# A change to a kernel

A Trainium2 kernel in Tile for eight cores. Each change is traced through the code before it is run; then its result is given, and at the end why.

## The kernel

This version passes the check below.

~~~python
import concourse.bass as bass
from concourse import mybir
from concourse.kernels.custom_comms.operand import get_peer_info
from concourse.libnrt import PhysicalAddress, logical_to_physical_core_id
BF = mybir.dt.bfloat16
F32 = mybir.dt.float32
ALU = mybir.AluOpType
ACT = mybir.ActivationFunctionType
ET = mybir.EngineType
PS = bass.MemoryType.PSUM
EC = [(0, 112), (112, 112), (224, 96)]
N_KB = 8
SHIFT = 32.0
def input_shard_spec():
    return {
        "x": ("core_a", ("core_b", "hbm"), None),
        "ctx_768": ("core_a", None, None),
    }
def kernel(tc, ins, outs):
    nc = tc.nc
    out = outs[0]
    x, ctx = ins["x"], ins["ctx_768"]
    ctx0 = ctx[0, :, :]
    with (
        tc.tile_pool(name="const", bufs=1) as cp,
        tc.tile_pool(name="work", bufs=1) as wp,
        tc.tile_pool(name="pt", bufs=14) as ptp,
        tc.manual_schedule(),
    ):
        x_sb = cp.tile([128, 320], BF, name="x_sb")
        tok = cp.tile([128, 192], BF, name="tok")
        wq0 = cp.tile([112, 3, 320], BF, name="wq0")
        wkd = cp.tile([96, 2, 320], BF, name="wkd")
        wk0 = cp.tile([96, 2, 320], BF, name="wk0")
        wvd = cp.tile([96, 2, 320], BF, name="wvd")
        wv0 = cp.tile([96, 2, 320], BF, name="wv0")
        wout = cp.tile([80, 4, 320], BF, name="wout")
        ctx_sb = cp.tile([128, N_KB, 192], BF, name="ctx_sb")
        wk1 = cp.tile([96, 2, 384], BF, name="wk1")
        wq1 = cp.tile([112, 3, 384], BF, name="wq1")
        wv1 = cp.tile([96, 2, 320], BF, name="wv1")
        wo = cp.tile([128, 3, 320], BF, name="wo")
        b0 = cp.tile([128, 320], BF, name="b0")
        sel0 = cp.tile([128, 128], BF, name="sel0")
        v_sb = cp.tile([128, N_KB, 20, 17], BF, name="v_sb")
        kbd = cp.tile([80, 4, 2, 48], BF, name="kbd")
        vbd = cp.tile([80, 4, 2, 48], BF, name="vbd")
        def rows(eng, t, w):
            eng.dma_start(out=t[:, 0:2, 0:320], in_=w[0:224, :].rearrange("(c p) e -> p c e", p=112))
            eng.dma_start(out=t[0:96, 2, 0:320], in_=w[224:320, :])
        def dcs(eng, t, w):
            eng.dma_start(out=t[:, :, 0:320], in_=w[:, :].rearrange("(c p) e -> p c e", p=96))
        zero = cp.tile([128, 512], BF, name="zero")
        ones = cp.tile([128, 128], BF, name="ones")
        ident = cp.tile([128, 128], BF, name="ident")
        nc.vector.memset(zero[:], 0.0)
        nc.vector.memset(tok[64:128, :], 0.0)
        nc.vector.memset(tok[32:64, :], 0.0)
        nc.vector.memset(b0[:], 0.0)
        nc.sync.dma_start(out=x_sb[:], in_=x[0, :, :])
        nc.gpsimd.memset(ident[:], 1.0)
        nc.gpsimd.affine_select(out=ident[:], in_=ident[:], compare_op=ALU.is_equal, fill=0.0, base=0,
                                pattern=[[-1, 128]], channel_multiplier=1)
        nc.scalar.dma_start(out=tok[0:32, :], in_=ctx0[0:32, :])
        nc.scalar.dma_start(out=tok[32:48, :], in_=ctx0[1008:1024, :])
        rows(nc.sync, wq0, ins["L0_xattn_w_q"])
        dcs(nc.scalar, wkd, ins["L0_xattn_w_k_dis"])
        nc.scalar.preload_act_table_set("natural_log_exp_and_others")
        dcs(nc.sync, wk0, ins["L0_xattn_w_k"])
        dcs(nc.sync, wvd, ins["L0_xattn_w_v_dis"])
        dcs(nc.sync, wv0, ins["L0_xattn_w_v"])
        nc.sync.dma_start(out=wout[:], in_=ins["L0_xattn_w_out"][:, :].rearrange("(c p) e -> p c e", p=80))
        nc.sync.dma_start(out=ctx_sb[:], in_=ctx0.rearrange("(p b) c -> p b c", b=N_KB))
        dcs(nc.sync, wk1, ins["L1_xattn_Wk"])
        rows(nc.sync, wq1, ins["L1_xattn_Wq"])
        dcs(nc.sync, wv1, ins["L1_xattn_Wv"])
        mpar = cp.tile([80, 2], F32, name="mpar")
        nc.gpsimd.memset(mpar[:], 1.0)
        nc.gpsimd.affine_select(out=mpar[:, 1:2], in_=mpar[:, 1:2], compare_op=ALU.is_ge, fill=0.0, base=-40,
                                pattern=[[0, 1]], channel_multiplier=1)
        nc.gpsimd.affine_select(out=mpar[:, 0:1], in_=mpar[:, 0:1], compare_op=ALU.is_ge, fill=0.0, base=39,
                                pattern=[[0, 1]], channel_multiplier=-1)
        b16 = cp.tile([96, 6], BF, name="b16")
        nc.gpsimd.memset(b16[:], 2.0)
        nc.gpsimd.memset(b16[:, 2:3], 1.0)
        nc.gpsimd.memset(b16[:, 5:6], 1.0)
        nc.gpsimd.affine_select(out=b16[:], in_=b16[:], compare_op=ALU.is_ge, fill=0.0, base=0,
                                pattern=[[-16, 6]], channel_multiplier=1)
        nc.gpsimd.affine_select(out=b16[:], in_=b16[:], compare_op=ALU.is_ge, fill=0.0, base=15,
                                pattern=[[16, 6]], channel_multiplier=-1)
        mq = cp.tile([128, 8], F32, name="mq")
        nc.gpsimd.memset(mq[:], 1.0)
        nc.gpsimd.affine_select(out=mq[:], in_=mq[:], compare_op=ALU.is_ge, fill=0.0, base=0,
                                pattern=[[-16, 8]], channel_multiplier=1)
        nc.gpsimd.affine_select(out=mq[:], in_=mq[:], compare_op=ALU.is_ge, fill=0.0, base=15,
                                pattern=[[16, 8]], channel_multiplier=-1)
        nc.gpsimd.dma_start(out=b0[0:1, :], in_=ins["L0_xattn_b_out"][:].unsqueeze(0))
        nc.gpsimd.dma_start(out=b0[1:2, :], in_=ins["L1_xattn_bo"][:].unsqueeze(0))
        w1o = ins["L1_xattn_Wo"]
        nc.gpsimd.dma_start(out=wo[0:64, 0, :], in_=w1o[0:64, :])
        nc.gpsimd.dma_start(out=wo[:, 1:3, :], in_=w1o[64:320, :].rearrange("(c p) e -> p c e", p=128))
        nc.vector.memset(kbd[:], 0.0)
        nc.vector.memset(ones[:], 1.0)
        nc.vector.memset(sel0[:], 0.0)
        nc.vector.memset(sel0[0:1, :], 1.0)
        nc.vector.memset(wk1[:, :, 320:384], 0.0)
        nc.vector.memset(wq1[:, :, 320:384], 0.0)
        nc.vector.memset(v_sb[:, :, :, 16:17], 1.0)
        xt = wp.tile([112, 3, 128], BF, name="xt")
        tokT = wp.tile([96, 2, 3, 16], BF, name="tokT")
        qt = wp.tile([80, 4, 128], BF, name="qt")
        e0t = wp.tile([96, 4, 128], BF, name="e0t")
        r0 = wp.tile([128, 4, 6], BF, name="r0")
        r16 = wp.tile([128, 4, 6, 16], BF, name="r16")
        p0 = wp.tile([96, 4, 128], BF, name="p0")
        vw = wp.tile([96, 4, 320], BF, name="vw")
        ctxT = wp.tile([96, 2, 1024], BF, name="ctxT")
        kt = wp.tile([128, 3, 1024], BF, name="kt")
        x1t = wp.tile([112, 3, 128], BF, name="x1t")
        qbd = wp.tile([128, 5, 4, 128], BF, name="qbd")
        x1b = wp.tile([128, 320], F32, name="x1b")
        def k1_mm(ps, m, h):
            for c in range(2):
                nc.tensor.matmul(ps[:], lhsT=wk1[:, c, m * 128:(m + 1) * 128],
                                 rhs=ctxT[:, c, h * 512:(h + 1) * 512], start=c == 0, stop=c == 1)
        def q1_mm(ps, m):
            for j, (e0, n) in enumerate(EC):
                nc.tensor.matmul(ps[:, 0:128], lhsT=wq1[0:n, j, m * 128:(m + 1) * 128], rhs=x1t[0:n, j, :],
                                 start=j == 0, stop=j == 2)
        def qbd_half(eng, ps, g, j0):
            hh = g % 2
            if eng is nc.scalar:
                for j in (j0, j0 + 1):
                    nc.scalar.mul(qbd[:, g, j, :], ps[:, 0:128], mq[:, hh * 4 + j:hh * 4 + j + 1])
            else:
                eng.tensor_tensor(qbd[:, g, j0:j0 + 2, :], ps[:, 0:128].unsqueeze(1).broadcast_to([128, 2, 128]),
                                  mq[:, hh * 4 + j0:hh * 4 + j0 + 2].unsqueeze(2).broadcast_to([128, 2, 128]),
                                  op=ALU.mult)
        def ctx_tr(ps, h):
            for i in range(4):
                for c in range(2):
                    nc.tensor.transpose(ps[:, c, i, :], ctx_sb[:, 4 * h + i, c * 96:(c + 1) * 96], ident[:])
        with tc.tile_pool(name="psF", bufs=8, space=PS) as psF:
            def bank(shape, dt=F32):
                return psF.tile(shape, dt, name="f", tag="f")
            junk = bank([128, 512])
            def warm(n, cols=512):
                for _ in range(n):
                    nc.tensor.matmul(junk[:, 0:cols], lhsT=zero[:, 0:128], rhs=zero[:, 0:cols], start=True, stop=True)
            warm(4)
            xps = [bank([112, 2, 128], BF), bank([96, 1, 128], BF)]
            for j, (e0, n) in enumerate(EC):
                nc.tensor.transpose(xps[j // 2][0:n, j % 2, :], x_sb[:, e0:e0 + n], ident[:])
            nc.vector.tensor_copy(xt[:, 0:2, :], xps[0][:])
            nc.scalar.copy(xt[0:96, 2, :], xps[1][:, 0, :])
            warm(3, 256)
            def q0_half(hf):
                qps = bank([80, 2, 128])
                for i in range(2):
                    m = 2 * hf + i
                    for j, (e0, n) in enumerate(EC):
                        nc.tensor.matmul(qps[:, i, :], lhsT=wq0[0:n, j, m * 80:(m + 1) * 80], rhs=xt[0:n, j, :],
                                         start=j == 0, stop=j == 2)
                if hf == 0:
                    nc.scalar.copy(qt[:, 0:2, :], qps[:])
                else:
                    nc.vector.tensor_copy(qt[:, 2:4, :], qps[:])
            q0_half(0)
            tps = bank([96, 2, 128], BF)
            for c in range(2):
                nc.tensor.transpose(tps[:, c, :], tok[:, c * 96:(c + 1) * 96], ident[:])
            nc.vector.tensor_copy(tokT[:], tps[:, :, 0:48].rearrange("p c (s t) -> p c s t", t=16))
            q0_half(1)
            def tok_proj(wdis, wan, ms):
                ps = bank([80, 2, 3, 16])
                for w, ts in ((wdis, slice(0, 3, 2)), (wan, slice(1, 2))):
                    for i, m in enumerate(ms):
                        for c in range(2):
                            nc.tensor.matmul(ps[:, i, ts, :], lhsT=w[:, c, m * 80:(m + 1) * 80],
                                             rhs=tokT[:, c, ts, :], start=c == 0, stop=c == 1)
                return ps
            def spread(eng, bd, hf, ps):
                ms = slice(2 * hf, 2 * hf + 2)
                ps = ps[:].rearrange("p m s t -> p m (s t)")
                if eng is nc.scalar:
                    nc.scalar.copy(bd[0:40, ms, 0, :], ps[0:40])
                    nc.scalar.mul(bd[:, ms, 1, :], ps, mpar[:, 1:2])
                else:
                    eng.tensor_tensor(bd[:, ms, :, :], ps.unsqueeze(2).broadcast_to([80, 2, 2, 48]),
                                      mpar[:].unsqueeze(1).unsqueeze(3).broadcast_to([80, 2, 2, 48]), op=ALU.mult)
            spread(nc.vector, kbd, 0, tok_proj(wkd, wk0, (0, 1)))
            spread(nc.scalar, kbd, 1, tok_proj(wkd, wk0, (2, 3)))
            vps = [tok_proj(wvd, wv0, (0, 1)), tok_proj(wvd, wv0, (2, 3))]
            for hf in range(2):
                spread(nc.vector, vbd, hf, vps[hf])
            for hf in range(2):
                s = bank([96, 2, 128])
                for i in range(2):
                    m = 2 * hf + i
                    nc.tensor.matmul(s[:, i, :], lhsT=kbd[:, m, :, :], rhs=qt[:, m, :], start=True, stop=True)
                nc.scalar.activation(e0t[:, 2 * hf:2 * hf + 2, :], s[:], ACT.Exp, scale=float(40 ** -0.5))
            def ctx_tr(h, c, eng):
                cps = bank([96, 4, 128], BF)
                for i in range(4):
                    nc.tensor.transpose(cps[:, i, :], ctx_sb[:, 4 * h + i, c * 96:(c + 1) * 96], ident[:])
                (nc.scalar.copy if eng is nc.scalar else eng.tensor_copy)(ctxT[:, c, 512 * h:512 * h + 512], cps[:])
            def vw_block(m):
                ps = bank([96, 320])
                nc.tensor.matmul(ps[:], lhsT=vbd[:, m, :, :], rhs=wout[:, m, :], start=True, stop=True)
                nc.scalar.copy(vw[:, m, :], ps[:])
            def l_half(hf):
                l = bank([128, 2, 6])
                for i in range(2):
                    nc.tensor.matmul(l[:, i, :], lhsT=e0t[:, 2 * hf + i, :], rhs=b16[:], start=True, stop=True)
                with nc.allow_low_precision("bf16 softmax normaliser"):
                    nc.vector.reciprocal(r0[:, 2 * hf:2 * hf + 2, :], l[:])
                nc.vector.tensor_copy(r16[:, 2 * hf:2 * hf + 2, :, :],
                                      r0[:, 2 * hf:2 * hf + 2, :].unsqueeze(3).broadcast_to([128, 2, 6, 16]))
            vw_block(0)
            ctx_tr(0, 0, nc.vector)
            l_half(0)
            l_half(1)
            vw_block(1)
            x1ps = [bank([112, 2, 128]), bank([96, 1, 128])]
            def x1_mm(lhs, rhs, first=False, last=False):
                for j, (e0, n) in enumerate(EC):
                    nc.tensor.matmul(x1ps[j // 2][0:n, j % 2, :], lhsT=lhs(e0, n), rhs=rhs, start=first and j != 1,
                                     stop=last and j != 0, skip_group_check=True)
            for hf in range(2):
                rb = bank([96, 2, 128])
                for i in range(2):
                    nc.tensor.matmul(rb[:, i, :], lhsT=r16[:, 2 * hf + i, :, :], rhs=ident[:], start=True, stop=True)
                nc.vector.tensor_tensor(p0[:, 2 * hf:2 * hf + 2, :], e0t[:, 2 * hf:2 * hf + 2, :], rb[:], op=ALU.mult)
            vw_block(2)
            vw_block(3)
            x1_mm(lambda e0, n: x_sb[:, e0:e0 + n], ident[:], first=True)
            x1_mm(lambda e0, n: b0[:, e0:e0 + n], sel0[:])
            ctx_tr(0, 1, nc.scalar)
            for m in range(4):
                x1_mm(lambda e0, n: vw[:, m, e0:e0 + n], p0[:, m, :], last=m == 3)
            kp = bank([128, 512])
            k1_mm(kp, 0, 0)
            nc.vector.tensor_copy(x1t[:, 0:2, :], x1ps[0][:])
            nc.scalar.copy(x1t[0:96, 2, :], x1ps[1][:, 0, :])
            nc.scalar.copy(kt[:, 0, 0:512], kp[:])
            q1 = [bank([128, 128]), bank([128, 128])]
            q1_mm(q1[0], 0)
            q1_mm(q1[1], 0)
            qbd_half(nc.vector, q1[0], 0, 0)
            qbd_half(nc.scalar, q1[1], 0, 2)
        with tc.tile_pool(name="psS", bufs=2, space=PS, reuse_waits="tile") as psS:
            psX = tc.tile_pool(name="psX", bufs=2, space=PS, reuse_waits="tile")
            pools = [psX.__enter__()]
            def mbank(shape, dt=F32):
                return pools[-1].tile(shape, dt, name="m", tag="m")
            def ctx_half(c):
                ps = mbank([96, 4, 128], BF)
                for i in range(4):
                    nc.tensor.transpose(ps[:, i, :], ctx_sb[:, 4 + i, c * 96:(c + 1) * 96], ident[:])
                nc.vector.tensor_copy(ctxT[:, c, 512:1024], ps[:])
            def k_half(m, h):
                ps = mbank([128, 512])
                k1_mm(ps, m, h)
                nc.vector.tensor_copy(kt[:, m, h * 512:(h + 1) * 512], ps[:])
            def v_block(kb, eng):
                ps = mbank([128, 320])
                for c in range(2):
                    nc.tensor.matmul(ps[:], lhsT=ctxT[:, c, kb * 128:(kb + 1) * 128], rhs=wv1[:, c, :],
                                     start=c == 0, stop=c == 1)
                eng.tensor_copy(v_sb[:, kb, :, 0:16], ps[:].rearrange("p (h d) -> p h d", d=16))
            def q_chunk(m, gs):
                ps = mbank([128, 128])
                q1_mm(ps, m)
                for g in gs:
                    qbd_half(nc.vector, ps, g, 0)
                    qbd_half(nc.vector, ps, g, 2)
            def residual():
                ps = mbank([128, 320])
                nc.tensor.matmul(ps[:], lhsT=ident[:], rhs=x_sb[:], start=True, stop=False)
                nc.tensor.matmul(ps[:], lhsT=ones[:], rhs=b0[:], start=False, stop=False)
                for m in range(4):
                    nc.tensor.matmul(ps[:], lhsT=p0[:, m, :], rhs=vw[:, m, :], start=False, stop=m == 3)
                nc.vector.tensor_copy(x1b[:], ps[:])
            V, G = nc.vector, nc.vector
            side = [
                [lambda: ctx_half(0), lambda: ctx_half(1), lambda: k_half(0, 1)],
                [lambda: q_chunk(0, (1,)), lambda: v_block(0, G), lambda: v_block(1, V)],
                [lambda: v_block(2, G), lambda: v_block(3, V), lambda: v_block(4, G), lambda: v_block(5, V)],
                [lambda: v_block(6, G), lambda: v_block(7, V), lambda: k_half(1, 0)],
                [lambda: q_chunk(1, (2, 3)), lambda: k_half(1, 1)],
                [lambda: residual()],
                [lambda: q_chunk(2, (4,))],
                [lambda: k_half(2, 0), lambda: k_half(2, 1)],
            ]
            units = [(g, kb) for g in range(5) for kb in range(N_KB)]
            o_bf = wp.tile([128, 20, 16], BF, name="o_bf")
            rl = wp.tile([128, 20], F32, name="rl")
            ot = wp.tile([128, 3, 128], BF, name="ot")
            och = [(0, 64), (64, 128), (192, 128)]
            o = None
            def finish_group(g):
                hs = slice(4 * g, 4 * g + 4)
                nc.vector.reciprocal(rl[:, hs], o[:, hs, 16])
                nc.vector.tensor_tensor(o_bf[:, hs, :], o[:, hs, 0:16],
                                        rl[:, hs].unsqueeze(2).broadcast_to([128, 4, 16]), op=ALU.mult)
                ch = {0: 0, 2: 1, 4: 2}.get(g)
                if ch is not None:
                    c0, n = och[ch]
                    t = mbank([128, 128], BF)
                    nc.tensor.transpose(t[0:n, :], o_bf[:].rearrange("p h d -> p (h d)")[:, c0:c0 + n], ident[:])
                    nc.vector.tensor_copy(ot[0:n, ch, :], t[0:n, :])
            def pv(tile_units, p):
                nonlocal o
                if o is None:
                    psX.__exit__(None, None, None)
                    psO = tc.tile_pool(name="psO", bufs=1, space=PS, reuse_waits="tile")
                    o = psO.__enter__().tile([128, 20, 17], F32, name="o")
                    psM = tc.tile_pool(name="psM", bufs=1, space=PS, reuse_waits="tile")
                    pools[:] = [psO, psM, psM.__enter__()]
                for i, (g, kb) in enumerate(tile_units):
                    for j in range(4):
                        nc.tensor.matmul(o[:, 4 * g + j, :], lhsT=p[:, i, j, :], rhs=v_sb[:, kb, 4 * g + j, :],
                                         start=g == 0 and kb == 0 and j == 0, stop=kb == 7 and j == 3,
                                         skip_group_check=True)
                    if kb == N_KB - 1:
                        finish_group(g)
            sizes = [1] + [3] * 13
            pend = []
            pos = 0
            for t, n in enumerate(sizes):
                us = units[pos:pos + n]
                pos += n
                s = psS.tile([128, 3, 4, 128], F32, name="s", tag="s")
                for i, (g, kb) in enumerate(us):
                    nc.tensor.matmul(s[:, i, :, :], lhsT=kt[:, g // 2, kb * 128:(kb + 1) * 128], rhs=qbd[:, g, :, :],
                                     start=True, stop=True)
                p = ptp.tile([128, 3, 4, 128], BF, name="p")
                nc.scalar.activation(p[:, 0:n, :, :], s[:, 0:n, :, :], ACT.Exp, scale=0.25, bias=-SHIFT)
                pend.append((us, p))
                for f in side[t] if t < len(side) else ():
                    f()
                while len(pend) > (1 if t > 7 else 9 - t if t > 4 else 9):
                    pv(*pend.pop(0))
            while pend:
                pv(*pend.pop(0))
            fin = mbank([128, 320])
            for ch, (c0, n) in enumerate(och):
                nc.tensor.matmul(fin[:], lhsT=ot[0:n, ch, :], rhs=wo[0:n, ch, :], start=ch == 0, stop=ch == 2)
            mine = wp.tile([128, 320], BF, name="mine")
            nc.vector.tensor_tensor(mine[:], fin[:], x1b[:], op=ALU.add)
            pools[1].__exit__(None, None, None)
            pools[0].__exit__(None, None, None)
        every = wp.tile([128, 8, 320], BF, name="every")
        nc.gpsimd.memset(every[:], 0.0)
        out_v = out.rearrange("b (r p) e -> p (b r) e", p=128)
        with tc.collective(replica_groups=[list(range(8))], shared_outs=[every[:]], sems=1) as cc:
            for arm in tc.SwitchCoreId([ET.Pool], n=128):
                rank = arm.logical % 8
                root = arm.logical - rank
                def pa_of(r):
                    return PhysicalAddress.from_phys(
                        logical_to_physical_core_id(root + r, arm.node_id_4, trn_type="TRN2"), node_id=arm.node_id_4)
                if rank == 0:
                    cc.wait_entry_barrier(synchronizes=[every[:]])
                    inc = sum(bin(get_peer_info(pa_of(r), arm.pa).peer_dma_mask).count("1") for r in range(1, 8))
                    cc.wait_inc(cc.sems[0], inc, acquire=[every[:]])
                else:
                    peer = get_peer_info(arm.pa, pa_of(0))
                    cc.remote_dma(every[:, rank, :], mine[:], remote_sem=cc.sems[0], pid=peer.peer_pid,
                                  routing_id=peer.peer_routing_id, dma_engine_mask=peer.peer_dma_mask)
        nc.sync.dma_start(out=out_v[:, 0, :], in_=mine[:])
        nc.scalar.dma_start(out=out_v[:, 1:8, :], in_=every[:, 1:8, :])
~~~

## The check

Each version is built for the chip and then run in the instruction-level simulator with its race detector on. The run must end, and the outputs must be finite and agree with the reference within bounds. A version can fail by a data race, a semaphore race, a deadlock, NaN or inf, wrong values, a read of memory that it has not written, or a refusal by the build. The simulator fills memory that was never written with NaN and refuses most reads of bytes that still belong to an earlier tile. Tile gives a tile its slot at its first write; tiles of one tag take their slots in the order in which the code first writes them, while other ready work may be reordered; a deadlock over slots is found when the kernel is built. The race detector takes semaphore waits and drains, with what follows from them, as order. Queue order serves between TensorE's matmuls and transposes, except in the row-tile case below; on another engine it does not order a compute instruction's write after an earlier compute instruction's read, whatever the distance. It also counts as data races, when nothing orders them, two engines on one PSUM bank and 32-partition quadrant, reads included; two matmuls from different row tiles of one tiling mode into one bank and quadrant; and two Pool instructions in which different Q7 cores both read or both write the same 16 partitions, the cores being counted from each operand's start partition. A wait on an engine's compute instruction covers its earlier compute instructions. Most reads of SBUF or PSUM bytes last written under another tensor's name are refused, padding included.

## Change 1, to the kernel above

~~~diff
--- before.py
+++ after.py
@@ -57,16 +57,16 @@
         nc.vector.memset(tok[64:128, :], 0.0)
         nc.vector.memset(tok[32:64, :], 0.0)
         nc.vector.memset(b0[:], 0.0)
+        nc.scalar.preload_act_table_set("natural_log_exp_and_others")
         nc.sync.dma_start(out=x_sb[:], in_=x[0, :, :])
+        nc.gpsimd.dma_start(out=tok[0:32, :], in_=ctx0[0:32, :])
+        nc.gpsimd.dma_start(out=tok[32:48, :], in_=ctx0[1008:1024, :])
         nc.gpsimd.memset(ident[:], 1.0)
         nc.gpsimd.affine_select(out=ident[:], in_=ident[:], compare_op=ALU.is_equal, fill=0.0, base=0,
                                 pattern=[[-1, 128]], channel_multiplier=1)
-        nc.scalar.dma_start(out=tok[0:32, :], in_=ctx0[0:32, :])
-        nc.scalar.dma_start(out=tok[32:48, :], in_=ctx0[1008:1024, :])
         rows(nc.sync, wq0, ins["L0_xattn_w_q"])
         dcs(nc.scalar, wkd, ins["L0_xattn_w_k_dis"])
-        nc.scalar.preload_act_table_set("natural_log_exp_and_others")
-        dcs(nc.sync, wk0, ins["L0_xattn_w_k"])
+        dcs(nc.scalar, wk0, ins["L0_xattn_w_k"])
         dcs(nc.sync, wvd, ins["L0_xattn_w_v_dis"])
         dcs(nc.sync, wv0, ins["L0_xattn_w_v"])
         nc.sync.dma_start(out=wout[:], in_=ins["L0_xattn_w_out"][:, :].rearrange("(c p) e -> p c e", p=80))
@@ -127,19 +127,6 @@
             for j, (e0, n) in enumerate(EC):
                 nc.tensor.matmul(ps[:, 0:128], lhsT=wq1[0:n, j, m * 128:(m + 1) * 128], rhs=x1t[0:n, j, :],
                                  start=j == 0, stop=j == 2)
-        def qbd_half(eng, ps, g, j0):
-            hh = g % 2
-            if eng is nc.scalar:
-                for j in (j0, j0 + 1):
-                    nc.scalar.mul(qbd[:, g, j, :], ps[:, 0:128], mq[:, hh * 4 + j:hh * 4 + j + 1])
-            else:
-                eng.tensor_tensor(qbd[:, g, j0:j0 + 2, :], ps[:, 0:128].unsqueeze(1).broadcast_to([128, 2, 128]),
-                                  mq[:, hh * 4 + j0:hh * 4 + j0 + 2].unsqueeze(2).broadcast_to([128, 2, 128]),
-                                  op=ALU.mult)
-        def ctx_tr(ps, h):
-            for i in range(4):
-                for c in range(2):
-                    nc.tensor.transpose(ps[:, c, i, :], ctx_sb[:, 4 * h + i, c * 96:(c + 1) * 96], ident[:])
         with tc.tile_pool(name="psF", bufs=8, space=PS) as psF:
             def bank(shape, dt=F32):
                 return psF.tile(shape, dt, name="f", tag="f")
@@ -153,7 +140,7 @@
                 nc.tensor.transpose(xps[j // 2][0:n, j % 2, :], x_sb[:, e0:e0 + n], ident[:])
             nc.vector.tensor_copy(xt[:, 0:2, :], xps[0][:])
             nc.scalar.copy(xt[0:96, 2, :], xps[1][:, 0, :])
-            warm(3, 256)
+            warm(5, 128)
             def q0_half(hf):
                 qps = bank([80, 2, 128])
                 for i in range(2):
@@ -216,26 +203,29 @@
                     nc.vector.reciprocal(r0[:, 2 * hf:2 * hf + 2, :], l[:])
                 nc.vector.tensor_copy(r16[:, 2 * hf:2 * hf + 2, :, :],
                                       r0[:, 2 * hf:2 * hf + 2, :].unsqueeze(3).broadcast_to([128, 2, 6, 16]))
-            vw_block(0)
-            ctx_tr(0, 0, nc.vector)
-            l_half(0)
-            l_half(1)
-            vw_block(1)
             x1ps = [bank([112, 2, 128]), bank([96, 1, 128])]
             def x1_mm(lhs, rhs, first=False, last=False):
                 for j, (e0, n) in enumerate(EC):
                     nc.tensor.matmul(x1ps[j // 2][0:n, j % 2, :], lhsT=lhs(e0, n), rhs=rhs, start=first and j != 1,
                                      stop=last and j != 0, skip_group_check=True)
+            x1_mm(lambda e0, n: x_sb[:, e0:e0 + n], ident[:], first=True)
+            x1_mm(lambda e0, n: b0[:, e0:e0 + n], sel0[:])
+            l_half(0)
+            vw_block(0)
+            l_half(1)
+            vw_block(1)
             for hf in range(2):
                 rb = bank([96, 2, 128])
                 for i in range(2):
                     nc.tensor.matmul(rb[:, i, :], lhsT=r16[:, 2 * hf + i, :, :], rhs=ident[:], start=True, stop=True)
                 nc.vector.tensor_tensor(p0[:, 2 * hf:2 * hf + 2, :], e0t[:, 2 * hf:2 * hf + 2, :], rb[:], op=ALU.mult)
-            vw_block(2)
-            vw_block(3)
-            x1_mm(lambda e0, n: x_sb[:, e0:e0 + n], ident[:], first=True)
-            x1_mm(lambda e0, n: b0[:, e0:e0 + n], sel0[:])
-            ctx_tr(0, 1, nc.scalar)
+                if hf == 0:
+                    vw_block(2)
+                    vw_block(3)
+            ctx_tr(0, 0, nc.scalar)
+            ctx_tr(0, 1, nc.vector)
+            ctx_tr(1, 0, nc.scalar)
+            ctx_tr(1, 1, nc.vector)
             for m in range(4):
                 x1_mm(lambda e0, n: vw[:, m, e0:e0 + n], p0[:, m, :], last=m == 3)
             kp = bank([128, 512])
@@ -246,34 +236,31 @@
             q1 = [bank([128, 128]), bank([128, 128])]
             q1_mm(q1[0], 0)
             q1_mm(q1[1], 0)
-            qbd_half(nc.vector, q1[0], 0, 0)
-            qbd_half(nc.scalar, q1[1], 0, 2)
+            nc.scalar.mul(qbd[:, 0, 3, :], q1[1][:, 0:128], mq[:, 3:4])
+            nc.vector.tensor_tensor(qbd[:, 0, 0:3, :], q1[0][:, 0:128].unsqueeze(1).broadcast_to([128, 3, 128]),
+                                    mq[:, 0:3].unsqueeze(2).broadcast_to([128, 3, 128]), op=ALU.mult)
         with tc.tile_pool(name="psS", bufs=2, space=PS, reuse_waits="tile") as psS:
             psX = tc.tile_pool(name="psX", bufs=2, space=PS, reuse_waits="tile")
             pools = [psX.__enter__()]
             def mbank(shape, dt=F32):
                 return pools[-1].tile(shape, dt, name="m", tag="m")
-            def ctx_half(c):
-                ps = mbank([96, 4, 128], BF)
-                for i in range(4):
-                    nc.tensor.transpose(ps[:, i, :], ctx_sb[:, 4 + i, c * 96:(c + 1) * 96], ident[:])
-                nc.vector.tensor_copy(ctxT[:, c, 512:1024], ps[:])
             def k_half(m, h):
                 ps = mbank([128, 512])
                 k1_mm(ps, m, h)
                 nc.vector.tensor_copy(kt[:, m, h * 512:(h + 1) * 512], ps[:])
-            def v_block(kb, eng):
+            def v_block(kb):
                 ps = mbank([128, 320])
                 for c in range(2):
                     nc.tensor.matmul(ps[:], lhsT=ctxT[:, c, kb * 128:(kb + 1) * 128], rhs=wv1[:, c, :],
                                      start=c == 0, stop=c == 1)
-                eng.tensor_copy(v_sb[:, kb, :, 0:16], ps[:].rearrange("p (h d) -> p h d", d=16))
+                nc.vector.tensor_copy(v_sb[:, kb, :, 0:16], ps[:].rearrange("p (h d) -> p h d", d=16))
             def q_chunk(m, gs):
                 ps = mbank([128, 128])
                 q1_mm(ps, m)
                 for g in gs:
-                    qbd_half(nc.vector, ps, g, 0)
-                    qbd_half(nc.vector, ps, g, 2)
+                    hh = g % 2 * 4
+                    nc.vector.tensor_tensor(qbd[:, g, :, :], ps[:].unsqueeze(1).broadcast_to([128, 4, 128]),
+                                            mq[:, hh:hh + 4].unsqueeze(2).broadcast_to([128, 4, 128]), op=ALU.mult)
             def residual():
                 ps = mbank([128, 320])
                 nc.tensor.matmul(ps[:], lhsT=ident[:], rhs=x_sb[:], start=True, stop=False)
@@ -281,16 +268,18 @@
                 for m in range(4):
                     nc.tensor.matmul(ps[:], lhsT=p0[:, m, :], rhs=vw[:, m, :], start=False, stop=m == 3)
                 nc.vector.tensor_copy(x1b[:], ps[:])
-            V, G = nc.vector, nc.vector
             side = [
-                [lambda: ctx_half(0), lambda: ctx_half(1), lambda: k_half(0, 1)],
-                [lambda: q_chunk(0, (1,)), lambda: v_block(0, G), lambda: v_block(1, V)],
-                [lambda: v_block(2, G), lambda: v_block(3, V), lambda: v_block(4, G), lambda: v_block(5, V)],
-                [lambda: v_block(6, G), lambda: v_block(7, V), lambda: k_half(1, 0)],
+                [lambda: k_half(0, 1)],
+                [lambda: q_chunk(0, (1,)), lambda: v_block(0)],
+                [lambda: v_block(1), lambda: v_block(2)],
+                [lambda: v_block(3), lambda: v_block(4)],
+                [lambda: k_half(1, 0), lambda: v_block(5)],
                 [lambda: q_chunk(1, (2, 3)), lambda: k_half(1, 1)],
+                [lambda: v_block(6), lambda: v_block(7)],
                 [lambda: residual()],
                 [lambda: q_chunk(2, (4,))],
-                [lambda: k_half(2, 0), lambda: k_half(2, 1)],
+                [lambda: k_half(2, 0)],
+                [lambda: k_half(2, 1)],
             ]
             units = [(g, kb) for g in range(5) for kb in range(N_KB)]
             o_bf = wp.tile([128, 20, 16], BF, name="o_bf")
@@ -339,7 +328,8 @@
                 pend.append((us, p))
                 for f in side[t] if t < len(side) else ():
                     f()
-                while len(pend) > (1 if t > 7 else 9 - t if t > 4 else 9):
+                lag = (9, 9, 9, 9, 9, 9, 9, 9, 9, 9, 9, 6, 3)
+                while len(pend) > (lag[t] if t < len(lag) else 1):
                     pv(*pend.pop(0))
             while pend:
                 pv(*pend.pop(0))
~~~

### Trace

1. Hunks in order.
   - Load hunk: `preload_act_table_set` moves to the front of the ScalarE queue, the two `tok` DMAs go from `nc.scalar` to `nc.gpsimd` ahead of the `ident` work, and `wk0` goes from sync to scalar.
   - Helpers: `qbd_half` and the outer `ctx_tr(ps, h)` disappear.
   - Warm-up: `warm(3, 256)` becomes `warm(5, 128)` on `junk`.
   - First PSUM phase (pool `psF`, tag "f", 8 banks): `x1ps` is opened before `l_half`/`vw_block`, with its residual and bias matmuls first. Four `ctx_tr` calls follow the `rb` loop.
   - `qbd` for group 0 splits as 3 heads on VectorE and 1 on ScalarE.
   - Second phase: `ctx_half` goes, `v_block` loses its engine argument, and `q_chunk` makes one [128,4,128] product.
   - `side` grows from 8 to 11 entries, and the backlog follows `lag`.

2. Loads. Does the `tok` DMA race the memset? `nc.vector.memset(tok[32:64, :], 0.0)` overlaps `tok[32:48]`; both name the same tile, so a tracked write-after-write gives the DMA a wait. Rows 0:32 come wholly from the other DMA and rows 48:128 from memsets, so all 128 rows are written before `nc.tensor.transpose(tps[:, c, :], tok...)`. The DMA is plain bf16 to bf16 HBM to SBUF, legal from GpSimd. It may delay `ident`, but nothing that the Pool queue awaits here depends on `ident`. `wk0` remains a whole-tile load under its own name; `tok_proj` waits on it wherever it is issued.

3. Removed names. `qbd_half` was called in the first phase and in `q_chunk`; both call sites are rewritten. The inner `def ctx_tr(h, c, eng)` is defined after the exp loop and before its first new call. `ctx_half` and `V, G` have no remaining uses, and every `v_block` call passes one argument.

4. `warm(5, 128)` writes `junk[:, 0:128]` from `zero[:, 0:128]`, each with `start=True`. Nothing reads `junk`. Closed.

5. `x1ps` accumulation. `x1_mm(..., first=True)`: j=0 has start on bank x1ps[0], clearing that 2 KiB bank in all four quadrants (M=112). j=1 has no start and finds clear bits in columns 128:256, so it overwrites. j=2 starts bank x1ps[1] with M=96. The bias call and the four `vw` calls then add. Does an intervening matmul clear those bits? `l`, `vw`, `rb` and `cps` are separate tiles in separate banks, so their starts reach other banks only. All of these matmuls start at SBUF partition 0.

6. Bias operands: `b0` comes from a VectorE memset plus two Pool DMAs, `sel0` from memsets, `x_sb` from sync. All are issued earlier and none waits on PE. The early bias matmul may stall PE until `b0` arrives, which costs time only.

7. Do the 8 "f" slots suffice with `x1ps` now long-lived? First-write order from there: x1ps[0], x1ps[1], l0, vw0, l1, vw1, rb0, vw2, vw3, rb1, cps×4, kp, q1×2. Under a strict rotation the ninth, vw3, would want x1ps[0]'s slot. Its release needs `last=m == 3`, which needs vw3, so that would be a cycle. Slots, however, come from a pool of free ones at first write. x1ps holds two and six remain.

8. Testing those six: for the tiles from l0 to the four `cps`, the reader (`reciprocal`, `scalar.copy` into `vw`, `tensor_tensor` into `p0`, the `ctxT` copy) is written right after its producer, and none depends on a later tile. l0 is freed by VectorE once read, vw0 by ScalarE, and so on. At vw3, at most l0, vw0, l1, vw1, rb0, vw2 hold the six, and l0 has its release already in the code. No cycle appears. The allocator's pick is not in the printed lines, so some doubt stays.

9. `ctx_tr(1, c)` reads `ctx_sb[:, 4..7, ...]` and writes `ctxT[:, c, 512:1024]`. The four calls cover both c and both halves, replacing `ctx_half` exactly. `cps` is [96,4,128] bf16, 1 KiB, one bank.

10. `qbd[:, 0]`: ScalarE fills j=3 with `mq[:, 3:4]` from q1[1]; VectorE fills 0:3 with `mq[:, 0:3]` from q1[0]. Separate banks, so no engine collision. The VectorE product has one PSUM input. In `q_chunk`, `g % 2 * 4` is 0 or 4, giving `mq[:, 0:4]` or `mq[:, 4:8]`, as before.

11. Score operands by trip.
    - t=0 takes (0,0) and t=1 takes (0,1..3), all from kt[0] first half.
    - t=2 takes (0,4..6), needing `k_half(0, 1)` from side[0].
    - t=3 takes (0,7),(1,0),(1,1), needing qbd[1] from side[1].
    - t=6 takes (2,0..2): `k_half(1, 0)` is side[4], qbd[2] is side[5].
    - t=7 reaches (2,4): `k_half(1, 1)` is side[5].
    - t=8 reaches (3,0): qbd[3] is side[5].
    - t=11 takes (3,7),(4,0),(4,1): qbd[4] is side[8], `k_half(2, 0)` is side[9].
    - t=12 takes (4,2..4): kt[2] second half is side[10].

    Every producer precedes its reader.

12. Backlog. After the append at t there are t+1 entries until t=9, when 10 > 9 pops tile 0. t=10 pops one, t=11 pops four (10 to 6), t=12 pops four (7 to 3), t=13 pops three (4 to 1), then one remains for the tail. That totals 14. `ptp` has bufs=14, so no `p` slot is reused. All `v_block`s end at side[6], before the first `pv`.

13. Pool swap. The first `pv` at t=9 runs after side[9], so `psX` closes with its tiles fully used; side[10] takes `psM`. Banks: psS 2×3 = 6, plus psX 2; later 6 + o (1360 bytes, 1 bank) + psM 1 = 8. Is one `psM` buffer enough? `k_half(2, 1)` copies out at once, as do the `finish_group` transposes, and `fin` comes last. `residual` is side[7], so `x1b` exists before `mine`.

14. Weighing: dependencies, shapes and counts close. The riskiest new access is x1ps held across vw0 to rb1; the reads into `vw` and `p0`, which free the other six banks before the next are needed, close it. The forecast is that the version passes, with a slot deadlock as the remaining risk.

Verdict before the run: it passes the check (chance of passing: 84 in 100).

### Result

The version passed the check.

## Why change 1 passed

A near version read memory that it had not written, or went out of bounds:

~~~text
concourse.bass_interp.WorkerFailure: Worker process crashed during simulation: 1 (exit code 1), 2 (exit code 1), 3 (exit code 1), 4 (exit code 1), 5 (exit code 1), 6 (exit code 1), 7 (exit code 1), 8 (exit code 1)
Worker 1 raised RuntimeError: Attempt to read data for sbuf tensor kt_182 (id: 39) accessed memory that's uninitialized
(The other workers' errors are in this exception's `raised`, and on stderr.)
~~~

From that version to this one:

~~~diff
--- before.py
+++ after.py
@@ -274,8 +274,7 @@
                 [lambda: v_block(1), lambda: v_block(2)],
                 [lambda: v_block(3), lambda: v_block(4)],
-                [lambda: v_block(5), lambda: v_block(6)],
-                [lambda: v_block(7), lambda: q_chunk(1, (2, 3))],
-                [lambda: k_half(1, 0)],
-                [lambda: k_half(1, 1)],
+                [lambda: k_half(1, 0), lambda: v_block(5)],
+                [lambda: q_chunk(1, (2, 3)), lambda: k_half(1, 1)],
+                [lambda: v_block(6), lambda: v_block(7)],
                 [lambda: residual()],
                 [lambda: q_chunk(2, (4,))],
@@ -330,5 +329,5 @@
                 for f in side[t] if t < len(side) else ():
                     f()
-                lag = (9, 9, 9, 9, 9, 9, 6, 5, 4, 3, 2)
+                lag = (9, 9, 9, 9, 9, 9, 9, 9, 9, 9, 9, 6, 3)
                 while len(pend) > (lag[t] if t < len(lag) else 1):
                     pv(*pend.pop(0))
~~~

The likeliest place to break was the deadline of each `k_half` against the score matmuls. Each trip first writes its scores from `lhsT=kt[:, g // 2, kb * 128:(kb + 1) * 128]` and only then runs `for f in side[t] if t < len(side) else (): f()`. So whatever the scores of trip t read must be written by side[t-1] at the latest. That rule comes from the code; Tile tracks a read after a write, but cannot supply a write that the code issues later.

`sizes = [1] + [3] * 13` puts units 16 to 18, (2,0) to (2,2), at t=6. They read kt[1], first half, so side[5] is the limit. This version has `k_half(1, 0)` in side[4]. At t=7, (2,4) and (2,5) need the second half by side[6], and `k_half(1, 1)` stands in side[5].

The near version had `[lambda: k_half(1, 0)]` as side[6] and `[lambda: k_half(1, 1)]` as side[7], each one trip late. Its run stopped on uninitialized data in `kt_182`. The message names only the tile; by the count of the trips, the first read of a slice not yet written is at t=6. `q_chunk(1, (2, 3))` was in side[5] in both versions, so `qbd` was on time. `v_block(6)` and `v_block(7)` could move to side[6] because the first `pv` comes at t=9.

On a chip. No chip run of this version is shown, and a pass in the simulator leaves that open.

The trace in hindsight. Step 11 decided it: it ran the trips and found each `k_half` and `q_chunk` ahead of its reader, the very order that the near version broke. Step 14 ranked the held x1ps banks as riskiest, whereas the near run shows the kt deadline. The pass settles the slot doubt of steps 7 and 8 for this build; step 8 rested on the allocator's choice, which is not printed. Step 2's bf16 source is inferred, as the DRAM dtype is not printed. Recounted: 1+1+4+4+3+1 = 14 tiles popped, and 6+2, then 6+1+1, = 8 banks. One slip: step 14 credits the reads into `vw` and `p0` with freeing all six other banks, but l0 and l1 are freed by the `reciprocal` into `r0`, as step 8 has it.

To carry over. When producers are rearranged in a list that runs after each trip's reads, list the units each trip consumes and check that every slice is written by the preceding trip's entry, one trip earlier than its first reader.
